# A change to a kernel

A Trainium2 kernel in raw Bass. Each change is traced through the code before it is run; then its result is given, and at the end why.

## The inputs

From the reference program:

~~~python
kernel_name = 'mk_conv_seq_d2_conv_nhwc768_r4_295d19'
~~~

The reference program's inputs, by name, type and shape:

~~~text
x: float32 [1, 48, 48, 192]
L0_conv_qkv_w: float32 [192, 576]
L0_conv_qkv_b: float32 [576]
L0_conv_proj_w: float32 [192, 192]
L0_conv_proj_b: float32 [192]
L0_conv_rel_pos_h: float32 [95, 16]
L0_conv_rel_pos_w: float32 [95, 16]
L0_conv_ln1_g: float32 [192]
L0_conv_ln1_b: float32 [192]
L0_conv_ln2_g: float32 [192]
L0_conv_ln2_b: float32 [192]
L0_conv_mlp_w1: float32 [192, 768]
L0_conv_mlp_b1: float32 [768]
L0_conv_mlp_w2: float32 [768, 192]
L0_conv_mlp_b2: float32 [192]
L1_conv_g1: float32 [192]
L1_conv_be1: float32 [192]
L1_conv_g2: float32 [192]
L1_conv_be2: float32 [192]
L1_conv_w1: float32 [8, 24, 24, 2]
L1_conv_b1: float32 [8, 24, 2]
L1_conv_w2: float32 [8, 24, 24, 2]
L1_conv_b2: float32 [8, 24, 2]
L1_conv_fc1_w: float32 [192, 768]
L1_conv_fc1_b: float32 [768]
L1_conv_fc2_w: float32 [768, 192]
L1_conv_fc2_b: float32 [192]
~~~

## The kernel

This version passes the check below. Parts that the changes do not touch are left out, as marked.

~~~python
from contextlib import ExitStack
import concourse.bass as bass
from concourse import mybir
F32 = mybir.dt.float32
F16 = mybir.dt.float16
ALU = mybir.AluOpType
ACT = mybir.ActivationFunctionType
AX = mybir.AxisListType.X
ds = bass.ds
S = 48
N = S * S
C = 192
C2 = C // 2
NH = 12
HD = C // NH
SCALE = HD ** -0.5
T = 96
NT = N // T
CT = 4
NC = NT // CT
CW = CT * T
HID = 4 * C
HM = HID // 128
KT = N // 128
QW = 2 * CW
# ... lines 26 to 34 left out
OR = 6
# ... lines 36 to 43 left out
KG = 5
# ... lines 45 to 51 left out
EPS = 1e-5
WS = 256.0
# ... lines 54 to 56 left out
def wait_used(eng, sem, count):
    if not (isinstance(count, int) and count <= 0):
        eng.wait_ge(sem, count)
def norm_stats(dve, nc, src, stats, mv, rstd, sem, n):
    dve.nop(nofuse=True)
    for t in range(CT):
        ins = nc.vector.bn_stats(stats[:, t, :], src[:, t, :])
    ins.then_inc(sem["stats"], 1)
    dve.wait_ge(sem["stats"], n + 1)
    dve.nop(nofuse=True)
    for t in range(CT):
        ins = nc.vector.bn_aggr(mv[:, t, :], stats[:, t, :])
    ins.then_inc(sem["mean"], 1)
    dve.wait_ge(sem["mean"], n + 1)
    nc.vector.tensor_scalar(rstd[:, 0, :], mv[:, :, 1], EPS, None, ALU.add).then_inc(sem["var"], 1)
def norm_chunk(dve, nc, src, stats, mv, rstd, dst, sem, n, dst_free, beside_root=lambda: None):
    norm_stats(dve, nc, src, stats, mv, rstd, sem, n)
    beside_root()
    dve.wait_ge(sem["rstd"], n + 1)
    dst_free()
    for t in range(CT):
        ins = nc.vector.tensor_scalar(dst[:, t, :], src[:, t, :], mv[:, t, 0:1], rstd[:, 1, t:t + 1],
                                      ALU.subtract, ALU.mult)
    ins.then_inc(sem["out"], 1)
def norm_root(pool, nc, rstd, sem, n):
    pool.wait_ge(sem["var"], n + 1)
    nc.gpsimd.tensor_tensor(rstd[:, 1, :], rstd[:, 0, :], rstd[:, 2, :], ALU.pow).then_inc(sem["rstd"], 1)
def build(nc, d, out):
    ctx = ExitStack()
    with ctx:
# ... lines 87 to 90 left out
        def norm_sems(name):
            return {k: sem(f"{name}_{k}") for k in ("stats", "mean", "var", "rstd", "out")}
        kq_d = nc.dram_tensor("kq_d", (2, 2, C, N), F16).ap()
        qw_d = nc.dram_tensor("qw_d", (2, C, N), F16).ap()
# ... lines 95 to 99 left out
        with ExitStack() as r:
            khl = sb("khl", [C2, 2, 4, 2, CW], F16, r)
# ... lines 102 to 111 left out
        gain = [sb(f"gain{i}", [C2, 2]) for i in range(3)]
        shift = [sb(f"shift{i}", [C2, 2]) for i in range(3)]
# ... lines 114 to 128 left out
        xh2 = [sb(f"xh{i}", [T, CT, C]) for i in range(2)]
        stats = sb("stats", [T, CT, 6])
        mv = sb("mv", [T, CT, 2])
        rstd = sb("rstd", [T, 3, CT])
        khlw = sb("khlw", [C2, 2, 2, 2, CW], F16)
# ... lines 134 to 138 left out
        with ExitStack() as r:
            rel = [sb(f"rel{i}", [2 * S, S, S], F32, r) for i in range(2)]
            rel_hi = [sb(f"rel_hi{i}", [2 * S, S, S], F16, r) for i in range(2)]
            xnt = [sb(f"xnt{i}", [C2 + 1, 2, CW], F32, r) for i in range(2)]
            xnk = [sb(f"xnk{i}", [C2 + 1, 2, CW], F32, r) for i in range(2)]
# ... lines 144 to 146 left out
        with ExitStack() as r:
            x1 = sb("x1", [T, NT, C], F32, r)
            xnt_all = sb("xnt_all", [C2, NC, 2, 2, CW], F16, r)
            r3 = sb("r3", [T, NT, C], F32, r)
# ... lines 151 to 166 left out
        with ExitStack() as r:
            v_ext = sb("v_ext", [128, 2, KT, 32], F32, r)
            prob = sb("prob", [128, 4, QW], F32, r)
            o_sb = sb("o_sb", [128, 2, CW], F32, r)
            w_up_f = [sb(f"w_up_f{i}", [C2, 2, HID], F32, r) for i in range(2)]
            w_dn_f = [sb(f"w_dn_f{i}", [128, HM, C], F32, r) for i in range(2)]
        with ExitStack() as r:
            hid_f = sb("hid_f", [128, HM, CW], F32, r)
# ... lines 175 to 183 left out
        hid = sb("hid", [128, HM, 2, CW], F16)
# ... lines 185 to 188 left out
        xnt_f = sb("xnt_f", [C2, 2, CW])
        f_in = sb("f_in", [2 * S, 2, KG * C + FPAD])
        at_t = sb("at_t", [C2 + 1, 2, CW])
        ps = ctx.enter_context(nc.psum_tensor("ps", [128, 8, 512], F32))
# ... lines 193 to 260 left out
        ln2 = norm_sems("ln2")
        t2_ps = sem("t2_ps")
        xn2_ok = sem("xn2_ok")
        up0 = {k: sem(f"mlp0_{k}") for k in ("up_ps", "act", "hi", "lo", "dn_ps", "sum")}
        up1 = {k: sem(f"mlp1_{k}") for k in ("up_ps", "act", "hi", "lo", "dn_ps", "sum")}
# ... lines 266 to 287 left out
        iw_ps = sem("iw_ps")
        x3_ok = sem("x3_ok")
# ... lines 290 to 292 left out
        ln4 = norm_sems("ln4")
        t4_ps = sem("t4_ps")
        xn4_ok = sem("xn4_ok")
# ... lines 296 to 300 left out
        def load(eng, dst, src):
            eng.dma_start(dst, src, allow_slow_non_contiguous=True).then_inc(consts, 16)
            NCONST[0] += 16
        def load_weights(eng):
            load(eng, w_proj[C2:C2 + 1, 1, :], d["L0_conv_proj_b"].rearrange("(o c) -> o c", o=1))
            load(eng, w_proj[0:C2, :, :], d["L0_conv_proj_w"].rearrange("(k p) n -> p k n", p=C2))
            for i, bu in enumerate(("L0_conv_mlp_b1", "L1_conv_fc1_b")):
                load(eng, b_up[i][:, :], d[bu].rearrange("(m p) -> p m", p=128))
            load(eng, gain[1][:, :], d["L0_conv_ln2_g"].rearrange("(k p) -> p k", p=C2))
            load(eng, shift[1][:, :], d["L0_conv_ln2_b"].rearrange("(k p) -> p k", p=C2))
            load(eng, gain[2][:, :], d["L1_conv_g2"].rearrange("(k p) -> p k", p=C2))
            load(eng, shift[2][:, :], d["L1_conv_be2"].rearrange("(k p) -> p k", p=C2))
            for i, nm in enumerate(("L0_conv_mlp_b2", "L1_conv_g1", "L1_conv_be1", "L1_conv_fc2_b")):
# ... lines 314 to 356 left out
        def is_at(n, head):
            return isinstance(n, int) and n == head
        def units_of(n):
            return units(is_at(n, 0), is_at(n, NH - 1))
        def flat(n):
            return [u for x in range(2 * STEPS) for u in units_of(n)[x]]
        before = [("max", 0, k) for k in range(GU)] + [("max", 1, k) for k in range(LEAD)]
# ... lines 364 to 367 left out
        def units_before(n):
            return len(before) + (0 if is_at(n, 0) else n * U_HEAD - 1)
# ... lines 370 to 373 left out
        def ring_slot(n, p, u):
            if is_at(n, NH - 1) and flat(n)[u][:2] == ("out", 1):
                return FREE_BANK
            return (len(before) + (0 if is_at(n, 0) else p * U_HEAD - 1) + u) % RING
# ... lines 378 to 382 left out
        POOL_TILES = 4
# ... lines 384 to 386 left out
        OP_ORDER = [(s, i) for tiles in (range(5), range(5, OT)) for s in (0, 2) for i in tiles]
# ... lines 388 to 400 left out
        def _(sp):
# ... lines 402 to 404 left out
            def load_q96(k, c2):
                cols = slice(2 * c2 * CW, 2 * (c2 + 1) * CW)
                for r, part in enumerate((0, 1, 0)):
                    src = (kq_d[1, part], qw_d[part])[k][:, cols].rearrange("(x m) t -> m x t", m=2 * HD)
                    dst = q96[k][2 * HD * r:2 * HD * (r + 1), :, :, cols].rearrange("p g i t -> p (g i) t")
                    sp.dma_start(dst, src).then_inc(qw_in if k else qh_in[c2], 16)
# ... lines 411 to 418 left out
            def first(dst, src):
                sp.dma_start(dst, src, allow_slow_non_contiguous=True).then_inc(first_in, 16)
# ... lines 421 to 428 left out
            first(gain[0][:, :], d["L0_conv_ln1_g"].rearrange("(k p) -> p k", p=C2))
            first(shift[0][:, :], d["L0_conv_ln1_b"].rearrange("(k p) -> p k", p=C2))
# ... lines 431 to 435 left out
            def store_kq(c, which):
                for i in which:
                    dst = kq_d[i // 2, :, (i % 2) * C2:(i % 2 + 1) * C2, c * CW:(c + 1) * CW]
                    sp.dma_start(dst.rearrange("l p t -> p l t"), khl[:, c % 2, i, :, :])\
                      .then_inc((k_out if i < 2 else q_rows_out)[c % 2], 16)
            for c in range(NC):
# ... lines 442 to 454 left out
                for i in range(2):
                    dst = qw_d[:, i * C2:(i + 1) * C2, c * CW:(c + 1) * CW]
# ... lines 457 to 462 left out
            def load_c(n, p, step=None):
                parts = [(qc[p][0:HD, :], kq_d[1, 0:1, ds(n * HD, HD), :]),
                         (kc[p][0:HD, :], kq_d[0, 0:1, ds(n * HD, HD), :])]
                for ab in range(2):
                    parts.append((qc[p][HD + ab * S:HD + (ab + 1) * S, :], rel_d[ab, ds(n, 1), :, 0, :]))
                for i, (dst, src) in enumerate(parts):
                    if step is not None:
                        sp.wait_ge(s_ps, step + i)
                    sp.dma_start(dst, src.rearrange("o p t -> (o p) t")).then_inc(c_in[p], 16)
            def load_k(n, p, step=None):
                for r, part in enumerate((0, 0, 1)):
# ... lines 474 to 478 left out
            def load_qv(n, q, b, step=None):
# ... lines 480 to 485 left out
                for r, part in enumerate((0, 1, 0)):
                    sp.dma_start(qv[r * HD:(r + 1) * HD, b, 0, :],
                                 kq_d[1, part, ds(n * HD, HD), q * QW:(q + 1) * QW]).then_inc(q_rows_in[b], 16)
                parts = []
                for i in range(3):
                    r = 3 * HD
                    parts.append((v3[r:r + 2 * R3, i, :, :], rows(0, i)))
                    r += 2 * R3
                    parts.append((v3[r:r + 2 * R3, :, i, :], rows(1, i)))
                for i, (dst, src) in enumerate(parts):
                    if step is not None:
                        wait_used(sp, s_ps, step + i + 1)
                    sp.dma_start(dst, src).then_inc(qv_in[b], 16)
# ... lines 499 to 505 left out
            def period(n, p):
                last = is_at(n, NH - 1)
                for q in range(1, NQ):
# ... lines 509 to 513 left out
                    if q == 2 and not last and not is_at(n, NH - 2):
                        load_c(n + 2, p, step + M_STEP)
                    if is_at(n, 0):
                        store_rel(3, i0=q - 1, i1=q, done=q_cols)
                    if is_at(n, 1):
                        load_mlp(q - 1, step + M_STEP + 3)
                    if is_at(n, 2) and q == 1:
                        load_weights(sp)
                    if is_at(n, 2) and q == 2:
                        load_transforms(sp)
                    if is_at(n, 3):
                        load_filters(sp, q - 1)
                    if is_at(n, 4) and q == 1:
# ... lines 527 to 531 left out
                if is_at(n, 0):
                    store_rel(3, i0=NQ - 1, done=q_cols)
                    sp.wait_ge(q_cols, LATE_STORES)
            def store_rel(s, cols=slice(0, N), i0=0, i1=H3, done=None):
                first_head = 2 * H3 * (s // 2)
                heads = rel_d[s % 2, first_head + 2 * i0:first_head + 2 * i1]
                for hl in range(2):
                    sp.dma_start(heads[:, :, hl, cols].rearrange("(i e) r t -> (e r) i t", e=2),
                                 stage[STAGE_OF[s]][hl][:, i0:i1, cols]).then_inc(done or q_out[s // 2], 16)
# ... lines 541 to 549 left out
            def load_first_c():
                for dst, src in ((qc, kq_d[1]), (kc, kq_d[0])):
                    sp.dma_start(dst[0][0:HD, :], src[0, 0:HD, :]).then_inc(c_in[0], 16)
# ... lines 553 to 557 left out
            store_rel(0, slice(0, N // 2))
            sp.wait_ge(op_lo, op_done(0, OT - 1))
            sp.dma_start(qc[0][HD:HD + S, :], stage[0][0][0:S, 0, :]).then_inc(c_in[0], 16)
            store_rel(0, slice(N // 2, N))
            sp.wait_ge(op_lo, op_done(1, OT - 1))
            sp.dma_start(qc[0][HD + S:HD + 2 * S, :], stage[2][0][0:S, 0, :]).then_inc(c_in[0], 16)
            store_rel(1, i0=0, i1=1, done=q_first)
# ... lines 565 to 570 left out
            store_rel(1, i0=1, done=q_rest)
            store_rel(2, slice(0, N // 2))
            sp.wait_ge(op_lo, op_done(3, OT - 1))
            sp.wait_ge(m_out, 16)
            store_rel(2, slice(N // 2, N))
# ... lines 576 to 601 left out
            def block0(c, more):
                if more:
                    load_xr(c + 1)
                if not is_at(c, 0):
# ... lines 606 to 622 left out
            f_load(0)
            f_load(1)
            for g in range(G):
                if g + 2 < G:
                    sp.wait_ge(fh_ps, g + 1)
                    f_load(g + 2)
                if g > 0:
                    f_store(g - 1)
# ... lines 631 to 637 stand in the diff
                sp.dma_start(out[c * CW:(c + 1) * CW, :].rearrange("(j p) c -> p j c", p=128), y_o[:, :, :])\
# ... lines 639 to 645 stand in the diff
                  .then_inc(x3t_in[c % 2], 16)
            def block1(c, more):
                if c + 2 < NC:
                    load_u2(c + 2)
                if not is_at(c, 0):
                    store_out(c - 1)
                if more:
                    to_wide_tiles(c + 1)
# ... lines 654 to 660 left out
        def _(pool):
            nc.gpsimd.memset(rstd[:, 2, :], -0.5).then_inc(exponent, 1)
# ... lines 663 to 676 left out
            norm_root(pool, nc, rstd, ln1, 0)
            norm_root(pool, nc, rstd, ln1, 1)
# ... lines 679 to 683 left out
            pool.wait_ge(ln1["rstd"], 2)
# ... lines 685 to 687 left out
            nc.gpsimd.tensor_scalar(half_of[:, 0:1], mask[:, 0:1], -1.0, 1.0, ALU.mult, ALU.add).then_inc(halves, 1)
            for c in range(NC):
                if c + 2 < NC:
                    norm_root(pool, nc, rstd, ln1, c + 2)
# ... lines 692 to 711 left out
            def split_weights(k):
                m, i, down = k // 4, k // 2 % 2, k % 2
                f, pair = (w_dn_f[i], w_dn[i]) if down else (w_up_f[i], w_up[i])
                hi, lo = (pair[:, 0, :, :], pair[:, 1, :, :]) if down else (pair[:, :, 0, :], pair[:, :, 1, :])
                if m == 0:
                    pool.wait_ge(w_mlp_in, 64)
                    nc.gpsimd.tensor_scalar(f[:, :, :], f[:, :, :], WS, None, ALU.mult).then_inc(w_scaled, 1)
# ... lines 719 to 722 left out
                else:
                    nc.gpsimd.tensor_tensor(lo, f[:, :, :], hi, ALU.subtract).then_inc(w_pair, 1)
# ... lines 725 to 745 left out
            def lo_of_hidden(c, sems, tiles=range(HM)):
                for m in tiles:
                    pool.wait_ge(sems["hi"], c * HM + m + 1)
                    nc.gpsimd.tensor_tensor(hid[:, m, 1, :], hid_f[:, m, :], hid[:, m, 0, :],
                                            ALU.subtract).then_inc(sems["lo"], 1)
            def bias_into(c, row, norm, done):
                pool.wait_ge(norm["out"], c + 1)
                x1_c = x1[:, ds(c * CT, CT), :]
                nc.gpsimd.tensor_tensor(x1_c, x1_c, rows[0:T, row:row + 1, :].to_broadcast([T, CT, C]),
                                        ALU.add).then_inc(done, 1)
            def block0(c, more):
                lo_of_hidden(c, up0, range(POOL_TILES))
                if more:
                    norm_root(pool, nc, rstd, ln2, c + 1)
                    bias_into(c + 1, 0, ln2, x1b_ok)
                if not is_at(c, 0):
                    if not more:
                        pool.wait_ge(up0["lo"], NC * HM)
                    skip(c - 1)
                if more:
                    norm_root(pool, nc, rstd, ln3, c)
                else:
                    for a in range(2):
                        pool.wait_ge(ln3["var"], NC + a)
                        nc.gpsimd.tensor_tensor(rstd[:, 1, a:CT:2], rstd[:, 0, a:CT:2], rstd[:, 2, a:CT:2],
                                                ALU.pow).then_inc(ln3["rstd"], 1)
            def skip(c):
                pool.wait_ge(h1_ok, c + 1 if c + 1 < NC else NC + 1)
                nc.gpsimd.tensor_tensor(r3[:, ds(c * CT, CT), :], h1[:, :, :], y_sb[:, :, :],
                                        ALU.add).then_inc(r3_ok, 1)
            norm_root(pool, nc, rstd, ln2, 0)
            bias_into(0, 0, ln2, x1b_ok)
            chunks(block0)
            skip(NC - 1)
            for b in range(2):
                nc.gpsimd.memset(f_in[:, b, KG * C:KG * C + FPAD], 0.0)
            nc.gpsimd.tensor_copy(f_b2[:, :, :, :], f_b2s[:, :].rearrange("p (g c) -> p g c", g=FG).unsqueeze(2)
                                  .to_broadcast([FP, FG, KG, FC])).then_inc(f_b2_ok, 1)
            nc.gpsimd.memset(f_a[:, 2 * FN:2 * FN + FPAD], 0.0).then_inc(f_pads, 1)
            def bias_into_wide(c):
                pool.wait_ge(x3t_in[c % 2], 16 * (c // 2 + 1))
                x = x3t[:, c % 2, :, :]
# ... lines 788 to 797 stand in the diff
            act.wait_ge(exponent, 1)
            nc.scalar.activation(table_in[:, :], rstd[:, 2, :], ACT.Copy)
            act.wait_ge(first_in, FIRST)
            nc.scalar.activation(w_qkv[0:C2, :, C:2 * C], w_qkv[0:C2, :, C:2 * C], ACT.Copy, scale=SCALE)
            nc.scalar.activation(w_qkv[C2:C2 + 1, 1, C:2 * C], w_qkv[C2:C2 + 1, 1, C:2 * C], ACT.Copy,
                                 scale=SCALE).then_inc(wk_ok, 1)
            def in_key_order(x):
                return x.rearrange("p (j a b) -> p a j b", j=3, b=R3)
            def gain_bias(c):
                act.wait_ge(t1_ps, c + 1)
                wait_used(act, v_ps, c - 1)
                for k in range(2):
                    ins = nc.scalar.activation(xnt[c % 2][0:C2, k, :], ps[0:C2, k, 0:CW], ACT.Identity,
                                               bias=shift[0][:, k:k + 1], scale=gain[0][:, k:k + 1])
                ins.then_inc(xnt_ok, 1)
                for k in range(2):
                    ins = nc.scalar.activation(in_key_order(xnk[c % 2][0:C2, k, :]),
                                               ps[0:C2, k, 0:CW].rearrange("p (a j b) -> p a j b", j=3, b=R3),
                                               ACT.Identity, bias=shift[0][:, k:k + 1],
                                               scale=gain[0][:, k:k + 1])
# ... lines 818 to 822 left out
            def table(i, e):
                act.wait_ge(rel_pair, i + 1)
                act.wait_ge(halves, 2)
                nc.scalar.activation(stat[i][:, :, e * S:(e + 1) * S], rel_hi[i][:, :, :], ACT.Copy,
                                     scale=half_of[:, e:e + 1]).then_inc(stat_done, 1)
            def high_parts(c, which):
                for j in which:
                    act.wait_ge(kq_ps, 4 * c + j + 1)
                    nc.scalar.activation(khl[:, c % 2, KQ_ORDER[j], 0, :], ps[0:C2, 2 + KQ_ORDER[j], 0:CW],
# ... lines 832 to 846 left out
            for tile, (s, i) in enumerate(OP_ORDER):
# ... lines 848 to 851 left out
            act.dma_start(m_d[0].rearrange("(k t) -> k t", t=128), mneg[:, :]).then_inc(m_out, 16)
            act.wait_ge(m_out, 16)
            act.dma_start(qv[QR:QR + 1, 0, :, :],
                          m_d[0:1, :].unsqueeze(1).to_broadcast([1, NV, QW])).then_inc(qv_in[0], 16)
            act.wait_ge(q_first, 32)
            act.wait_ge(q_rest, 32)
            def attn_transposed(c, bank=4):
                act.wait_ge(at_ps, c + 1)
# ... lines 860 to 872 stand in the diff
                    act.wait_ge(s_ps, n * STEPS + s + 1)
                    if not (is_at(n, 0) and s < 4):
                        act.wait_ge(pv_ps, n * PAIRS + (s - 4) // 2 + 1)
                    nc.scalar.activation(prob[:, s4(p, s), :].rearrange("p (a b) -> p a b", a=2),
                                         ps[:, 3 + 2 * (s % 2):5 + 2 * (s % 2), 0:CW],
                                         ACT.Exp).then_inc(p_ok, 1)
                    if s == 1 and not is_at(n, 0):
                        out_group(n - 1, 1 - p, NQ - 1)
                    elif s % GS == 1 and s > 1:
                        out_group(n, p, s // GS - 1)
                    if is_at(n, NH - 1):
                        if s == AT_SLOT // 2 + 1:
                            attn_transposed(0, 0)
                        if s == NORM_SLOT // 2 + 1:
                            norm_transposed(0, 0, t2_ps, xn2_ok, 0)
            def out_group(n, p, q):
# ... lines 889 to 892 left out
                elif q == 1 and not is_at(n, 0):
                    act.wait_ge(unit_ps, units_to(n, "out", -1))
                elif q == 0 and not is_at(n, 0):
                    act.wait_ge(unit_ps, units_to(n - 1, "out", 1))
                nc.scalar.activation(o_sb[:, par, :], ps[:, 7, 0:CW], ACT.Copy).then_inc(o_ok, 1)
# ... lines 898 to 903 left out
            for layer in range(2):
                ins = nc.scalar.activation(f_w[FR:FP, layer, :, 0, 0:FC], f_w[FR:FP, layer, :, 0, 0:FC], ACT.Copy,
                                           scale=-1.0)
# ... lines 907 to 910 left out
            def gelus(c, i, sems, between):
                wait_used(act, sems["lo"], c * HM)
                def hi(m):
                    act.wait_ge(sems["act"], c * HM + m + 1)
                    nc.scalar.activation(hid[:, m, 0, :], hid_f[:, m, :], ACT.Copy).then_inc(sems["hi"], 1)
                for m in range(HM):
# ... lines 917 to 919 left out
                    nc.scalar.activation(hid_f[:, m, :], ps[:, m % 2, 0:CW], ACT.Gelu,
                                         bias=b_up[i][:, m:m + 1], scale=1 / WS).then_inc(sems["act"], 1)
# ... lines 922 to 931 left out
            def block0(c, more):
                gelus(c, 0, up0, lambda: attn_transposed(c + 1) if more else None)
                if more:
                    norm_transposed(c + 1, 0, t2_ps, xn2_ok)
# ... lines 936 to 958 left out
            for g in range(G):
                act.wait_ge(f1_ps, g + 1)
                wait_used(act, f2_ps, g)
                for j in range(FG):
                    w = KG * S
                    ins = nc.scalar.activation(f_a[:, j * w:(j + 1) * w],
                                               ps[0:FP, 2 + j // 2, j % 2 * w:(j % 2 + 1) * w],
                                               ACT.Relu, bias=f_b1[:, j:j + 1])
# ... lines 967 to 972 left out
            def block1(c, more):
                gelus(c, 1, up1, lambda: None)
                if more:
                    norm_transposed(c + 1, 1, t4_ps, xn4_ok)
            norm_transposed(0, 1, t4_ps, xn4_ok)
            chunks(block1)
        @block.tensor
        def _(pe):
            def mm(o, l, r, start=True, stop=True):
                return nc.tensor.matmul(o, l, r, start=start, stop=stop)
            def mm_quarters(bank, w, l, r):
                for c in range(0, 128, 32):
                    ins = nc.tensor.matmul(ps[c:c + 32, bank, 0:w], l[:, c:c + 32], r, start=True, stop=True,
                                           tile_position=(0, c))
                return ins
# ... lines 988 to 996 stand in the diff
            pe.wait_ge(first_in, FIRST)
            def transpose_chunk(c):
                pe.wait_ge(ln1["out"], c + 1)
                wait_used(pe, xnk_ok, c)
                transposes(xh2[c % 2], 0).then_inc(t1_ps, 1)
            def warm_up(count):
                for _ in range(count):
                    mm(ps[:, 7, 0:128], ident[:, :], ident[:, :])
# ... lines 1005 to 1009 left out
            for c in range(NC):
# ... lines 1011 to 1013 left out
                for j, i in enumerate(KQ_ORDER):
# ... lines 1015 to 1021 left out
                    mm(ps[0:C2, 2 + i, 0:CW], w_qkv[0:C2, 0, col:col + C2], xn[0:C2, 0, :], stop=False)
                    mm(ps[0:C2, 2 + i, 0:CW], w_qkv[:, 1, col:col + C2], xn[:, 1, :],
# ... lines 1024 to 1034 left out
            def op_tile(s, i):
# ... lines 1036 to 1038 left out
                for j in range(OR):
                    r, bank = OR * i + j, ps[0:2 * S, 2 * (tile % 4) + j // 3, 0:9 * S]
                    if s % 2 == 0:
                        x = q96[0][:, g, :, r * S:(r + 1) * S]
                        o = bank.rearrange("p (n y) -> p n y", n=H3)[:, :, (j % 3) * S:(j % 3 + 1) * S]
                    else:
                        x = q96[1][:, g, :, :].rearrange("p i (b w h) -> p (i b) w h", b=NC, w=S)[:, :, r, :]
                        o = bank.rearrange("p (y x z) -> p y x z", y=3, z=8)[:, j % 3, :, :]
# ... lines 1047 to 1056 left out
            def ring_unit(n, p, unit, count, slot):
# ... lines 1058 to 1060 left out
                if kind == "max" and is_at(n, 0) and group == NQ and k == 0:
# ... lines 1062 to 1064 left out
                if not (isinstance(count, int) and count < RING):
                    ends = is_at(n, NH - 1) and kind == "out" and group > 0
# ... lines 1067 to 1085 left out
            def attn_transposed(c, bank=4):
                if c > 1:
                    pe.wait_ge(unit_ok, U_ALL)
                wait_used(pe, xn2_ok, 2 * c)
                transposes(attn[:, c * CT:(c + 1) * CT, :], bank).then_inc(at_ps, 1)
            def project(c, bank=6):
                pe.wait_ge(att_ok, c + 1)
                for t in range(CT):
                    for k in range(2):
                        ins = mm(ps[0:T, bank + t // 2, (t % 2) * C:(t % 2 + 1) * C],
# ... lines 1096 to 1103 stand in the diff
            pe.wait_ge(v_one, 1)
            pe.wait_ge(onehot_k_in[0], 80)
            pe.wait_ge(sel_in, 16)
            def scores(n, p, s, j):
                k0, q = (s % GS) * 128, s // GS
                if j == 0 and (s >= 2 or not is_at(n, 0)):
                    pe.wait_ge(p_ok, n * STEPS + s - 1)
                v = (2 - s % GS // 6) * 3 + 2 - s % 3
# ... lines 1112 to 1114 left out
                ins = mm_quarters(3 + 2 * (s % 2) + j, CW, ka[0:QR + 1, p, k0:k0 + 128],
                                  qv[0:QR + 1, (p + q) % 2, v, j * CW:(j + 1) * CW])
                if j == 1:
                    ins.then_inc(s_ps, 1)
            def values(n, p, s):
                q = s // GS
                pe.wait_ge(p_ok, n * STEPS + s + 2)
                if s % GS == 0 and not (is_at(n, 0) and q == 0):
                    pe.wait_ge(o_ok, n * NQ + q)
                for e in range(2):
                    for j in range(2):
                        r = 32 * (2 * e + j)
                        ins = nc.tensor.matmul(ps[r:r + 32, 7, 0:CW], v_ext[:, p, (s + e) % GS, :],
                                               prob[:, s4(p, s + e), j * CW:(j + 1) * CW],
# ... lines 1129 to 1131 left out
            def period(n, p):
                at, u = units_of(n), 0
                if is_at(n, 1):
                    pe.wait_ge(onehot_k_in[1], 80)
                pe.wait_ge(k_in[p], 48 * ((n // 2) + 1))
                def slot_units(x):
                    nonlocal u
                    if is_at(n, NH - 1):
                        if x == AT_SLOT:
                            pe.wait_ge(unit_ok, units_before(n) + u)
                            attn_transposed(0, 0)
                        if x == PROJECT_SLOT:
                            pe.wait_ge(at_one, 1)
# ... lines 1145 to 1151 stand in the diff
                for s in range(0, STEPS, 2):
                    scores(n, p, s, 0)
                    scores(n, p, s, 1)
                    slot_units(2 * s)
                    scores(n, p, s + 1, 0)
                    slot_units(2 * s + 1)
                    scores(n, p, s + 1, 1)
                    slot_units(2 * s + 2)
                    if s == 0 and not is_at(n, 0):
# ... lines 1161 to 1175 left out
            def up(c, i, sems, before_tile):
                x = chunk_of(xnt_all, c)
                def hi_products(m):
                    wait_used(pe, sems["act"], c * HM + m - 1 if m > 1 or not is_at(c, 0) else 0)
                    for k in range(2):
                        for part in range(2):
                            mm(ps[:, m % 2, 0:CW], w_up[i][:, k, part, m * 128:(m + 1) * 128], x[:, k, 0, :],
                               start=(k == 0 and part == 0), stop=False)
                def lo_products(m):
                    for k in range(2):
                        ins = mm(ps[:, m % 2, 0:CW], w_up[i][:, k, 0, m * 128:(m + 1) * 128], x[:, k, 1, :],
# ... lines 1187 to 1199 left out
            def down(c, i, sems, half_way):
                W, late = (T, (1, 3)) if i == 0 else (128, (1,))
                def hi_products(t, tiles):
                    for m in tiles:
                        for part in range(2):
                            mm(down_tile(t), hid[:, m, 0, t * W:(t + 1) * W], w_dn[i][:, part, m, :],
                               start=(m == 0 and part == 0), stop=False)
                def lo_products(t):
                    for m in range(HM):
                        ins = mm(down_tile(t), hid[:, m, 1, t * W:(t + 1) * W], w_dn[i][:, 0, m, :],
                                 start=False, stop=(m == HM - 1))
                    return ins
                apart = i == 0 and c == NC - 1
                def down_tile(t):
                    return ps[0:W, (4 if apart and t in late else 2) + t // 2, (t % 2) * C:(t % 2 + 1) * C]
                wait_used(pe, sems["sum"], c)
                for tiles in (range(HM - 2), range(HM - 2, HM - 1), range(HM - 1, HM)):
                    pe.wait_ge(sems["hi"], c * HM + tiles.stop)
                    for t in (0, 2):
                        hi_products(t, tiles)
                if i == 1:
                    half_way()
                pe.wait_ge(sems["lo"], (c + 1) * HM)
                for t in (0, 2):
                    ins = lo_products(t)
                if apart:
                    ins.then_inc(sems["dn_ps"], 1)
                if i == 0:
                    half_way()
                for t in late:
                    hi_products(t, range(HM))
                    ins = lo_products(t)
                ins.then_inc(sems["dn_ps"], 1)
# ... lines 1233 to 1238 left out
            def block0(c, more):
                def project_next():
                    if is_at(c, 0):
# ... lines 1242 to 1244 left out
                up(c, 0, up0, {2: lambda: attn_transposed(c + 1), 4: project_next} if more else {})
                if is_at(c, 0):
                    pe.wait_ge(unit_ok, U_ALL)
                down(c, 0, up0, lambda: norm_transposed(c + 1, ln2, t2_ps) if more else None)
                if c > 0:
                    if more:
# ... lines 1251 to 1257 left out
            for a in range(2):
# ... lines 1259 to 1261 left out
                stay_awake((12, 44)[a], 0, hid[:, 0, 0, :])
# ... lines 1263 to 1275 left out
            def layer1(g):
                pe.wait_ge(fx_ok, g + 1)
                wait_used(pe, fa_ok, g)
                for j in range(FG):
                    cols = slice(j % 2 * KG * S, (j % 2 + 1) * KG * S)
                    ins = mm(ps[0:FP, 2 + j // 2, cols],
                             f_w[:, 0, j, :, :].rearrange("p r c -> p (r c)")[:, 0:FP], f_x[:, j // 2, cols])
# ... lines 1283 to 1298 left out
            def inverse(g):
                pe.wait_ge(fo_ok, g + 1)
                wait_used(pe, fu_ok, g)
                for a in range(2):
                    if g == G - 1:
                        pe.wait_ge(fo_ok, G + a)
                    ins = mm(ps[0:2 * S, 6 + a, 0:FN], dft_hi[:, :], f_o[:, a, :])
                    if g == G - 1 and a == 0:
                        ins.then_inc(fi_ps, 1)
                ins.then_inc(fi_ps, 1)
# ... lines 1309 to 1313 left out
            for g in range(G):
                layer1(g)
                if g + 1 < G:
                    transform(g + 1)
                if g > 0:
                    inverse(g - 1)
                layer2(g)
            stay_awake(4, 3, hid[:, 0, 0, :])
            inverse(G - 1)
# ... lines 1323 to 1342 stand in the diff
        def _(dve):
            def norm1(c):
                dve.wait_ge(x_in[c % 2], 16 * (c // 2 + 1))
                norm_chunk(dve, nc, xin2[c % 2], stats, mv, rstd, xh2[c % 2], ln1, c,
                           lambda: wait_used(dve, t1_ps, c - 1))
            norm1(0)
            norm1(1)
            def table_parts(i):
                dve.wait_ge(rel_h16, i + 1)
                dve.wait_ge(halves, 1)
                nc.vector.scalar_tensor_tensor(out=rel_hi[i][:, :, :], in0=rel_hi[i][:, :, :],
                                               scalar=mask[:, 2:3], in1=rel[i][:, :, :],
                                               op0=ALU.mult, op1=ALU.add).then_inc(rel_pair, 1)
            for c in range(NC):
# ... lines 1357 to 1360 left out
                for j, i in enumerate(KQ_ORDER):
                    dve.wait_ge(kq_hi, 4 * c + j + 1)
                    lo, hi, x = khl[:, c % 2, i, 1, :], khl[:, c % 2, i, 0, :], ps[0:C2, 2 + i, 0:CW]
                    nc.vector.tensor_tensor(lo, x, hi, ALU.subtract).then_inc(kq_lo, 1)
# ... lines 1365 to 1370 left out
            for tile, (s, i) in enumerate(OP_ORDER):
                dve.wait_ge(op_hi, tile + 1)
                (out_hi, out_lo), x = operand_tiles(s, i)
                nc.vector.tensor_tensor(out_lo, x, out_hi, ALU.subtract).then_inc(op_lo, 1)
# ... lines 1375 to 1377 left out
            def lo_of_input(c, i):
                dve.wait_ge(x_hi, i * NC + c + 1)
                x = chunk_of(xnt_all, c)
                nc.vector.tensor_tensor(x[:, :, 1, :], xnt_f[:, :, :], x[:, :, 0, :], ALU.subtract).then_inc(x_lo, 1)
            def projected(c, bank=6, beside_root=lambda: None):
                dve.wait_ge(pr_ps, c + 1)
                dve.wait_ge(xr_in, 16 * (c + 1))
                x1_c = x1[:, ds(c * CT, CT), :]
                nc.vector.tensor_tensor(x1_c.rearrange("p (a b) c -> p a (b c)", a=2), ps[0:T, bank:bank + 2, 0:2 * C],
                                        xin[:, :, :].rearrange("p (a b) c -> p a (b c)", a=2),
                                        ALU.add).then_inc(x1_ok, 1)
                dve.wait_ge(x1_ok, c + 1)
                norm_chunk(dve, nc, x1_c, stats, mv, rstd, xh2[0], ln2, c,
                           lambda: wait_used(dve, t2_ps, c), beside_root)
            def ring_unit(n, p, unit, count, slot):
# ... lines 1393 to 1395 left out
                if kind == "max":
                    if k == 0:
                        wait_used(dve, mx_red, 0 if is_at(n, 0) and group < NQ else n * NQ + group - 2)
# ... lines 1399 to 1404 left out
                elif kind == "mt":
                    if not (is_at(n, 0) and group == 0):
                        dve.wait_ge(m_out, 16 * (n * NQ + group))
                    nc.vector.tensor_scalar(mneg[:, :], ps[0:GT, slot, 0:128], -1.0, None,
                                            ALU.mult).then_inc(unit_ok, 1)
                else:
# ... lines 1411 to 1417 left out
                    nc.vector.tensor_tensor(a.rearrange("p (h t) c -> p h t c", h=2), o[:, :, :, 0:HD],
                                            r.unsqueeze(3).to_broadcast([T, 2, CT, HD]),
                                            ALU.mult).then_inc(unit_ok, 1)
            def period(n, p):
                for u, unit in enumerate(flat(n)):
                    if is_at(n, NH - 1) and unit[:2] == ("out", 1):
                        projected(0, 0)
                    ring_unit(n, p, unit, units_before(n) + u, ring_slot(n, p, u))
            for u, unit in enumerate(before):
# ... lines 1427 to 1437 left out
            def mlp_sum(c, sems, res_ok, free):
# ... lines 1439 to 1441 left out
                nc.vector.scalar_tensor_tensor(out=y_sb[:, :, :].rearrange("p (a b) c -> p a (b c)", a=2),
                                               in0=ps[0:T, 2:4, 0:2 * C], scalar=1 / WS,
                                               in1=x1[:, ds(c * CT, CT), :].rearrange("p (a b) c -> p a (b c)", a=2),
                                               op0=ALU.mult, op1=ALU.add).then_inc(sems["sum"], 1)
            def lo_of_hidden(c, sems, tiles):
                for m in tiles:
                    dve.wait_ge(sems["hi"], c * HM + m + 1)
                    nc.vector.tensor_tensor(hid[:, m, 1, :], hid_f[:, m, :], hid[:, m, 0, :],
                                            ALU.subtract).then_inc(sems["lo"], 1)
            def last_norm():
                x1_c = x1[:, (NC - 1) * CT:NC * CT, :]
                dve.wait_ge(x1b_ok, NC)
                dve.wait_ge(r3_ok, NC - 1)
                for a in range(2):
                    dve.wait_ge(up0["dn_ps"], NC + a)
                    nc.vector.scalar_tensor_tensor(out=y_sb[:, a:CT:2, :], in0=ps[0:T, 2 + 2 * a:4 + 2 * a, a * C:(a + 1) * C],
                                                   scalar=1 / WS, in1=x1_c[:, a:CT:2, :],
                                                   op0=ALU.mult, op1=ALU.add).then_inc(up0["sum"], 1)
                    dve.wait_ge(up0["sum"], NC + a)
                    dve.nop(nofuse=True)
                    for t in (a, a + 2):
                        ins = nc.vector.bn_stats(stats[:, t, :], y_sb[:, t, :])
                    ins.then_inc(ln3["stats"], 1)
                    dve.wait_ge(ln3["stats"], NC + a)
                    dve.nop(nofuse=True)
                    for t in (a, a + 2):
                        ins = nc.vector.bn_aggr(mv[:, t, :], stats[:, t, :])
                    ins.then_inc(ln3["mean"], 1)
                    dve.wait_ge(ln3["mean"], NC + a)
                    nc.vector.tensor_scalar(rstd[:, 0, a:CT:2], mv[:, a:CT:2, 1], EPS, None,
                                            ALU.add).then_inc(ln3["var"], 1)
                    for t in (a, a + 2):
                        ins = nc.vector.scalar_tensor_tensor(out=xh2[1][:, t, :], in0=y_sb[:, t, :],
                                                             scalar=mv[:, t, 0:1], in1=rows[0:T, 1, :],
                                                             op0=ALU.subtract, op1=ALU.mult)
                    ins.then_inc(h1_mul, 1)
                    dve.wait_ge(h1_mul, NC + a)
                    dve.wait_ge(ln3["rstd"], NC + a)
                    dve.wait_ge(fw_ps, NC - 1)
                    for t in (a, a + 2):
                        ins = nc.vector.scalar_tensor_tensor(out=h1[:, t, :], in0=xh2[1][:, t, :],
                                                             scalar=rstd[:, 1, t:t + 1], in1=rows[0:T, 2, :],
                                                             op0=ALU.mult, op1=ALU.add)
                    ins.then_inc(h1_ok, 1)
            def block0(c, more):
                tiles = range(POOL_TILES, HM)
                if more:
                    projected(c + 1, 6, lambda: lo_of_hidden(c, up0, tiles))
                    lo_of_input(c + 1, 0)
                else:
                    lo_of_hidden(c, up0, tiles)
# ... lines 1493 to 1496 left out
                norm_stats(dve, nc, y_sb, stats, mv, rstd, ln3, c)
                for t in range(CT):
                    ins = nc.vector.scalar_tensor_tensor(out=xh2[1][:, t, :], in0=y_sb[:, t, :], scalar=mv[:, t, 0:1],
                                                         in1=rows[0:T, 1, :], op0=ALU.subtract, op1=ALU.mult)
                ins.then_inc(h1_mul, 1)
                dve.wait_ge(h1_mul, c + 1)
                dve.wait_ge(ln3["rstd"], c + 1)
                wait_used(dve, fw_ps, c)
                wait_used(dve, r3_ok, c)
                for t in range(CT):
                    ins = nc.vector.scalar_tensor_tensor(out=h1[:, t, :], in0=xh2[1][:, t, :],
                                                         scalar=rstd[:, 1, t:t + 1], in1=rows[0:T, 2, :],
                                                         op0=ALU.mult, op1=ALU.add)
                ins.then_inc(h1_ok, 1)
            chunks(block0)
            def shrink(count, g, h):
                dve.wait_ge(f2_ps, count)
                dve.wait_ge(f_b2_ok, 1)
                nc.vector.tensor_tensor(f_y[:, h, :], ps[0:FP, 4:6, 0:FN][:, h, :],
                                        f_b2[:, :, :, :].rearrange("p (a g) f c -> p a (g f c)", a=2)[:, h, :],
                                        ALU.add).then_inc(fy_ok, 1)
                dve.wait_ge(fy_ok, count)
                nc.vector.tensor_scalar(f_c[:, h, :], f_y[:, h, :], -LAM, LAM, ALU.max, ALU.min).then_inc(fc_ok, 1)
                dve.wait_ge(fc_ok, count)
                wait_used(dve, fi_ps, g)
                nc.vector.tensor_tensor(f_o[:, h, :], f_y[:, h, :], f_c[:, h, :], ALU.subtract).then_inc(fo_ok, 1)
            for g in range(G - 1):
                shrink(g + 1, g, slice(0, 2))
# ... lines 1525 to 1539 stand in the diff
                else:
                    lo_of_hidden(c, up1, range(2))
                lo_of_hidden(c, up1, range(2, HM))
                if more:
                    lo_of_input(c + 1, 1)
                dve.wait_ge(up1["dn_ps"], c + 1)
                dve.wait_ge(x3b_ok, c + 1)
                wait_used(dve, y_out, 16 * c)
                x3 = x3t[:, c % 2, :, :].rearrange("p t c -> p (t c)")
                y = y_o[:, :, :].rearrange("p t c -> p (t c)")
                nc.vector.scalar_tensor_tensor(out=y[:, 0:2 * C], in0=ps[:, 2, 0:2 * C], scalar=1 / WS,
                                               in1=x3[:, 0:2 * C], op0=ALU.mult, op1=ALU.add)
# ... lines 1552 to 1558 stand in the diff
_FLAT = ("L0_conv_qkv_w", "L0_conv_proj_w", "L0_conv_proj_b", "L0_conv_ln1_g", "L0_conv_ln1_b", "L0_conv_ln2_g",
         "L0_conv_ln2_b", "L0_conv_mlp_w1", "L0_conv_mlp_b1", "L0_conv_mlp_w2", "L0_conv_mlp_b2", "L1_conv_g1",
         "L1_conv_be1", "L1_conv_g2", "L1_conv_be2", "L1_conv_fc1_w", "L1_conv_fc1_b", "L1_conv_fc2_w",
         "L1_conv_fc2_b")
def constants():
    import numpy as np
    r = np.arange(S)
    c = {"c_ident": np.eye(128, dtype=np.float32)}
    mask = np.zeros((128, 3), np.float32)
# ... lines 1568 to 1630 left out
~~~

## The check

Each version is built for the chip and then run in the instruction-level simulator with its race detector on. The run must end, and the outputs must be finite and agree with the reference within bounds. A version can fail by a data race, a semaphore race, a deadlock, NaN or inf, wrong values, a read of memory that it has not written, or a refusal by the build. The simulator fills memory that was never written with NaN and refuses most reads of bytes that still belong to an earlier tile. The race detector takes semaphore waits and drains, with what follows from them, as order. Queue order serves between TensorE's matmuls and transposes, except in the row-tile case below; on another engine it does not order a compute instruction's write after an earlier compute instruction's read, whatever the distance. It also counts as data races, when nothing orders them, two engines on one PSUM bank and 32-partition quadrant, reads included; two matmuls from different row tiles of one tiling mode into one bank and quadrant; and two Pool instructions in which different Q7 cores both read or both write the same 16 partitions, the cores being counted from each operand's start partition. A wait on an engine's compute instruction covers its earlier compute instructions. Most reads of SBUF or PSUM bytes last written under another tensor's name are refused, padding included.

## Change 1, to the kernel above

~~~diff
--- before.py
+++ after.py
@@ -631,7 +631,7 @@
             f_store(G - 1)
             sp.wait_ge(fu_out, 32 * G)
             def load_u2(c):
-                wait_used(sp, iw_ps, c)
+                wait_used(sp, iw_ps, c + 1 if c > 0 else 0)
                 sp.dma_start(u_sb[:, :, :], u2_t[:, ds(c * CT, CT), :]).then_inc(u2_in, 16)
             def store_out(c):
                 sp.wait_ge(up1["sum"], c + 1)
@@ -639,7 +639,7 @@
                   .then_inc(y_out, 16)
             def to_wide_tiles(c):
                 rows_c = x3_d[c * CW:(c + 1) * CW, :]
-                sp.wait_ge(x3_ok, c + 1)
+                sp.wait_ge(x3_ok, c + 2)
                 sp.dma_start(rows_c.rearrange("(t p) c -> p t c", p=T), x1[:, ds(c * CT, CT), :]).then_inc(x3_out, 16)
                 sp.wait_ge(x3_out, 16 * (c + 1))
                 sp.dma_start(x3t[:, c % 2, :, :], rows_c.rearrange("(j p) c -> p j c", p=128))\
@@ -788,10 +788,13 @@
                 nc.gpsimd.tensor_tensor(x, x, rows[:, 3:4, :].to_broadcast([128, 3, C]), ALU.add).then_inc(x3b_ok, 1)
             def block1(c, more):
                 if more:
-                    norm_root(pool, nc, rstd, ln4, c + 1)
+                    norm_root(pool, nc, rstd, ln4, c + 2)
                 pool.wait_ge(up1["lo"], (c + 1) * HM)
                 bias_into_wide(c)
-            norm_root(pool, nc, rstd, ln4, 0)
+            for a in range(2):
+                pool.wait_ge(ln4["var"], a + 1)
+                nc.gpsimd.tensor_tensor(rstd[:, 1, 2 * a:2 * a + 2], rstd[:, 0, 2 * a:2 * a + 2],
+                                        rstd[:, 2, 2 * a:2 * a + 2], ALU.pow).then_inc(ln4["rstd"], 1)
             chunks(block1)
         @block.scalar
         def _(act):
@@ -860,13 +863,15 @@
                 wait_used(act, pr_ps, c)
                 nc.scalar.activation(at_t[0:C2, :, :], ps[0:C2, bank:bank + 2, 0:CW], ACT.Copy).then_inc(att_ok, 1)
             def norm_transposed(c, i, ps_sem, done, bank=4):
-                act.wait_ge(ps_sem, c + 1)
                 wait_used(act, x_lo, c + i * NC)
-                for k in range(2):
-                    nc.scalar.activation(xnt_f[:, k, :], ps[0:C2, bank + k, 0:CW], ACT.Identity,
-                                         bias=shift[1 + i][:, k:k + 1], scale=gain[1 + i][:, k:k + 1])\
-                      .then_inc(done, 1)
-                act.wait_ge(done, 2 * c + 2)
+                parts = [slice(0, CW // 2), slice(CW // 2, CW)] if i == 1 and is_at(c, 0) else [slice(0, CW)]
+                for a, cols in enumerate(parts):
+                    act.wait_ge(ps_sem, c + i + a + (0 if i == 1 and is_at(c, 0) else 1))
+                    for k in range(2):
+                        nc.scalar.activation(xnt_f[:, k, cols], ps[0:C2, bank + k - 4 * a, cols], ACT.Identity,
+                                             bias=shift[1 + i][:, k:k + 1], scale=gain[1 + i][:, k:k + 1])\
+                          .then_inc(done, 1)
+                act.wait_ge(done, 2 * (c + i) + 2)
                 nc.scalar.activation(chunk_of(xnt_all, c)[:, :, 0, :], xnt_f[:, :, :], ACT.Copy).then_inc(x_hi, 1)
             def period(n, p):
                 for s in range(STEPS):
@@ -988,9 +993,9 @@
             def stay_awake(count, bank, x):
                 for _ in range(count):
                     mm(ps[:, bank, 0:CW], x[:, 0:128], x[:, 0:CW])
-            def transposes(src, bank):
+            def transposes(src, bank, tiles=range(CT)):
                 for k in range(2):
-                    for t in range(CT):
+                    for t in tiles:
                         ins = nc.tensor.transpose(ps[0:C2, bank + k, t * T:(t + 1) * T],
                                                   src[:, t, k * C2:(k + 1) * C2], ident[0:T, 0:T])
                 return ins
@@ -1096,8 +1101,8 @@
                                  at_t[0:C2 + k, k, t * T:(t + 1) * T], w_proj[0:C2 + k, k, :],
                                  start=(k == 0), stop=(k == 1))
                 ins.then_inc(pr_ps, 1)
-            def norm_transposed(c, norm, done, bank=4):
-                pe.wait_ge(norm["out"], c + 1)
+            def norm_transposed(c, norm, done, halved=0, bank=4):
+                pe.wait_ge(norm["out"], c + 1 + halved)
                 transposes(xh2[0], bank).then_inc(done, 1)
             for u, unit in enumerate(before):
                 ring_unit(0, 0, unit, u, u % RING)
@@ -1145,7 +1150,7 @@
                             project(0, 0)
                         if x == NORM_SLOT:
                             pe.wait_ge(x1_ok, 1)
-                            norm_transposed(0, ln2, t2_ps, 0)
+                            norm_transposed(0, ln2, t2_ps, bank=0)
                     for unit in at[x]:
                         ring_unit(n, p, unit, units_before(n) + u, ring_slot(n, p, u))
                         u += 1
@@ -1323,20 +1328,23 @@
             stay_awake(42, 3, hid[:, 0, 0, :])
             def inverse_w(c):
                 pe.wait_ge(u2_in, 16 * (c + 1))
-                wait_used(pe, x3_ok, c)
+                wait_used(pe, x3_ok, c + 1 if c > 0 else 0)
                 for j in range(2):
                     ins = mm(ps[0:T, 6 + j, 0:2 * C], idft_w[:, :],
                              u_sb[:, 2 * j:2 * j + 2, :].rearrange("p t c -> p (t c)"))
-                ins.then_inc(iw_ps, 1)
+                    if c == 0 or j == 1:
+                        ins.then_inc(iw_ps, 1)
             def block1(c, more):
                 if more:
                     inverse_w(c + 1)
                 up(c, 1, up1, {})
-                down(c, 1, up1, lambda: norm_transposed(c + 1, ln4, t4_ps) if more else None)
+                down(c, 1, up1, lambda: norm_transposed(c + 1, ln4, t4_ps, 1) if more else None)
             pe.wait_ge(fu_ok, G)
             inverse_w(0)
-            stay_awake(30, 3, hid[:, 0, 0, :])
-            norm_transposed(0, ln4, t4_ps)
+            stay_awake(16, 3, hid[:, 0, 0, :])
+            for a in range(2):
+                pe.wait_ge(ln4["out"], a + 1)
+                transposes(xh2[0], 4 - 4 * a, range(2 * a, 2 * a + 2)).then_inc(t4_ps, 1)
             stay_awake(8, 3, hid[:, 0, 0, :])
             chunks(block1)
         @block.vector
@@ -1525,15 +1533,40 @@
             for a in range(2):
                 shrink(G + a, G - 1, slice(a, a + 1))
             dve.wait_ge(r3_ok, NC)
+            def first_inverse():
+                x3_c, r3_c = x1[:, 0:CT, :], r3[:, 0:CT, :]
+                for a in range(2):
+                    tiles = slice(2 * a, 2 * a + 2)
+                    dve.wait_ge(iw_ps, a + 1)
+                    nc.vector.tensor_tensor(x3_c[:, tiles, :], ps[0:T, 6 + a, 0:2 * C].rearrange("p (t c) -> p t c", t=2),
+                                            r3_c[:, tiles, :], ALU.add).then_inc(x3_ok, 1)
+                    dve.wait_ge(x3_ok, a + 1)
+                    dve.nop(nofuse=True)
+                    for t in (2 * a, 2 * a + 1):
+                        ins = nc.vector.bn_stats(stats[:, t, :], x3_c[:, t, :])
+                    ins.then_inc(ln4["stats"], 1)
+                    dve.wait_ge(ln4["stats"], a + 1)
+                    dve.nop(nofuse=True)
+                    for t in (2 * a, 2 * a + 1):
+                        ins = nc.vector.bn_aggr(mv[:, t, :], stats[:, t, :])
+                    ins.then_inc(ln4["mean"], 1)
+                    dve.wait_ge(ln4["mean"], a + 1)
+                    nc.vector.tensor_scalar(rstd[:, 0, tiles], mv[:, tiles, 1], EPS, None, ALU.add).then_inc(ln4["var"], 1)
+                for a in range(2):
+                    dve.wait_ge(ln4["rstd"], a + 1)
+                    for t in (2 * a, 2 * a + 1):
+                        ins = nc.vector.tensor_scalar(xh2[0][:, t, :], x3_c[:, t, :], mv[:, t, 0:1], rstd[:, 1, t:t + 1],
+                                                      ALU.subtract, ALU.mult)
+                    ins.then_inc(ln4["out"], 1)
             def inverse(c, beside_root):
-                dve.wait_ge(iw_ps, c + 1)
+                dve.wait_ge(iw_ps, c + 2)
                 x3_c = x1[:, ds(c * CT, CT), :]
                 nc.vector.tensor_tensor(x3_c.rearrange("p (a b) c -> p a (b c)", a=2), ps[0:T, 6:8, 0:2 * C],
                                         r3[:, ds(c * CT, CT), :].rearrange("p (a b) c -> p a (b c)", a=2),
                                         ALU.add).then_inc(x3_ok, 1)
-                dve.wait_ge(x3_ok, c + 1)
-                norm_chunk(dve, nc, x3_c, stats, mv, rstd, xh2[0], ln4, c,
-                           lambda: wait_used(dve, t4_ps, c), beside_root)
+                dve.wait_ge(x3_ok, c + 2)
+                norm_chunk(dve, nc, x3_c, stats, mv, rstd, xh2[0], ln4, c + 1,
+                           lambda: wait_used(dve, t4_ps, c + 1), beside_root)
             def block1(c, more):
                 if more:
                     inverse(c + 1, lambda: lo_of_hidden(c, up1, range(2)))
@@ -1552,7 +1585,7 @@
                 nc.vector.scalar_tensor_tensor(out=y[:, 2 * C:3 * C], in0=ps[:, 3, 0:C], scalar=1 / WS,
                                                in1=x3[:, 2 * C:3 * C], op0=ALU.mult, op1=ALU.add)\
                   .then_inc(up1["sum"], 1)
-            inverse(0, lambda: None)
+            first_inverse()
             lo_of_input(0, 1)
             chunks(block1)
         assert NCONST[0] == ALL_CONSTS, (NCONST[0], ALL_CONSTS)
~~~

### Trace

**Step 1. Hunks in order.** NC = 24/4 = 6, CT = 4, CW = 384, CW/2 = 192, T = 96.
- SP `load_u2`: wait on `iw_ps` becomes c+1 for c>0. Touches `u_sb`.
- SP `to_wide_tiles`: `x3_ok` wait c+2. Touches `x1`, `x3_d`, `x3t`.
- Pool `block1`: `norm_root` index c+2. The first root is split into two column halves of `rstd`.
- ACT `norm_transposed`: `x_lo` wait first, two column parts for i=1, c=0 (banks 4,5 then 0,1), new counts on `ps_sem` and `done`.
- PE `transposes` gains `tiles`; PE `norm_transposed` gains `halved` before `bank`; the period call now passes `bank=0`.
- PE `inverse_w`: new `x3_ok` count, and an `iw_ps` increment per bank for c=0. `block1` passes halved 1.
- PE prologue: 16 warm matmuls, transposes split over banks 4,5 and 0,1.
- DVE `first_inverse` is new; `inverse(c)` shifts `iw_ps`, `x3_ok`, ln4 and `t4_ps` by one; the call is replaced.

**Step 2. `iw_ps`.** `inverse_w(0)` gives two increments (banks 6, 7), every later one gives one at j==1, so after chunk c the value is c+2. `load_u2(1)` waits 2, both chunk-0 matmuls having read `u_sb`. `load_u2(5)` waits 6, chunk 4 complete. DVE `first_inverse` waits 1 and 2, `inverse(1)` waits 3, `inverse(5)` waits 7. All are exact. Is `c > 0` legal on c? The callers already compute `if c + 2 < NC`, and PE block0 has `if c > 0`, so nothing new is asked of c.

**Step 3. `x3_ok`.** `first_inverse` adds two, `inverse(c)` adds one, giving c+2. `to_wide_tiles(0)` waits 2, so the whole of `x1[:, 0:4]` has landed before the store; for c=5 it waits 7. `inverse_w(1)` waits 2, both banks read; `inverse_w(5)` waits 6, chunk 4 read. In `first_inverse` the DVE reads bank 6 after `iw_ps` 1 while PE may still write bank 7: different banks, and a collision needs the same bank. Bank 6 holds `u_sb[:, 0:2]`, bank 7 holds `u_sb[:, 2:4]`, matching `tiles = slice(2 * a, 2 * a + 2)`.

**Step 4. ln4 family.** stats, mean, var, rstd and out each get two increments from chunk 0. Then `inverse(c)` uses n = c+1: `inverse(1)` waits stats 3, mean 3, rstd 3, and produces the third of stats, mean, var and out. Pool in block1(0) calls `norm_root` with 2, which waits var 3; block1(4) calls it with 6, waiting var 7, and DVE `inverse(5)` has n = 6 and makes the seventh. PE in block1(0) waits `out` c+1+halved = 1+1+1 = 3; block1(4) waits 7. Matched.

**Step 5. `t4_ps` and `xn4_ok`.** PE adds two for chunk 0, then one each. ACT for i=1, c=0 waits 0+1+0+0 = 1 and then 2. For c=1: 1+1+0+1 = 3; for c=5: 7. For i=0: c+0+0+1 = c+1, as it was. `done`: four increments at i=1, c=0, and the wait is 2*(0+1)+2 = 4; c=1 totals 6 and waits 6. i=0 stays at 2c+2. DVE `dst_free` in `inverse(1)` waits `t4_ps` 2, so both halves of `xh2[0]` have been read; `inverse(5)` waits 6. Correct again.

**Step 6. Data races inside `first_inverse`.** Does half 1 overwrite anything half 0 still uses? `stats`, `mv` and `rstd[:, 0, ...]` are written at tiles 2,3 while tiles 0,1 may be read by bn_aggr or Pool: disjoint bytes. Reads after writes on DVE: x1 add then `wait_ge(x3_ok, a + 1)`; bn_stats then the stats wait; bn_aggr then the mean wait; `rstd` row 1 through the `rstd` wait. Earlier readers: `last_norm` waits ln3 mean, `h1_mul` and ln3 rstd, which cover older reads of `stats`, `mv` and `rstd[:, 0]`. Its reads of `rstd[:, 1]` precede the DVE instruction that raises ln4 var, which Pool waits on.
Into `inverse(1)`: it overwrites `mv` only after its own stats wait, which covers the earlier normalising reads; `rstd[:, 0, :]` only after Pool's reads, observed through `ln4["rstd"]` 1 and 2. Pool's rewrite of `rstd[:, 1, :]` follows var 3, later than those reads. PE reads `xh2[0]` tiles 0,1 after out 1 while DVE writes tiles 2,3: disjoint.

**Step 7. Banks 0 and 1, the new PSUM destination.** PE half 1 writes `ps[0:96, 0+k, 192:384]`, and ACT reads `bank + k - 4 * a` = 0+k at cols 192:384: same place. ACT reads banks 4,5 meanwhile, never the pair PE is writing. Who read banks 0,1 before? layer1 uses 2,3, the DVE shrink reads 4:6, inverse uses 6,7; the transform stage is left out, yet its result `f_x` is gated by `pe.wait_ge(fx_ok, g + 1)` for every g, long before. If its evacuation used 0,1, that wait orders it as far as printed lines show.
Who writes next? `up(0, 1)` writes bank 0 at m=0 and bank 1 at m=1, with `wait_used(... 0)` giving no act wait at c=0. Could it catch ACT still reading? Those matmuls read `x[:, k, 0, :]`, which ACT writes after `act.wait_ge(done, 4)`; the wait on `x_hi` must stand in the left-out lines of `up`, and any wait for the chunk's data covers ACT's reads. stay_awake(8) writes bank 3 only.

**Step 8. Banks 4, 5 for chunk 1.** PE `norm_transposed(1)` follows `up(0)`, which had that same data dependence, so ACT's bank 4,5 reads are over. The first use of 4,5 follows `ln4["out"]` 1, a DVE instruction later than the shrink reads.

**Step 9. `xnt_f` and swapped waits.** Chunk 0 writes columns 0:192 and 192:384 of both k: fully covered before the copy. `x_lo` >= 6 at i=1, c=0 was met in layer 0, so moving it ahead blocks nothing. Old reads by ACT's copy precede `x_hi`, then `x_lo`, so they are ordered.

**Step 10. Cycles, shapes, operands.** Chain: PE inverse_w(0), DVE half 0 and half 1, Pool both roots, DVE normalises, PE transposes, ACT, `x_hi`, `lo_of_input(0, 1)`. PE waits only on earlier links; SP's `load_u2(1)` waits 2, already produced. No cycle. Shapes: [96,2,192] everywhere in the add, [96,2] in var and pow. Pool touches SBUF only; DVE takes one PSUM input. The signature change: period uses `bank=0`, block0 passes three arguments, and no printed call gives an old positional bank.

**Step 11. Weighing.** Every counter shift agrees at the first, middle and last trips. The riskiest new access is the transposes and ACT read in banks 0,1 just before `up` reuses them; `act.wait_ge(done, 2 * (c + i) + 2)` ahead of the `x_hi` increment closes it, together with `fx_ok` for the earlier users. No fault found; the forecast is a pass, with the residual doubt in the left-out transform and `up` lines.

Verdict before the run: it passes the check (chance of passing: 88 in 100).

### Result

The version passed the check. It also gave the right result on a Trainium2 chip.

## Why change 1 passed

A near version failed with a data race:

~~~text
PsumBankConflict: PSUM bank conflict (core 0): PE WRITE(ps) and the earlier Activation READ(ps) both use PSUM bank 4, partitions 0-31, and nothing orders them: the earlier instruction is Activation instruction #916 and engine PE is only synchronized with Activation instructions through #915.
Prior Instruction I-4118 : ACT Activation wait:S[t4_ps]>=1 out=[dt.float32@xnt_f_set:[[768, 96], [1, 192]]] in=[dt.float32@ps_set+2048:[[4096, 96], [1, 192]], dt.float32@shift2_set:[[2, 96], [1, 1]], dt.float32@gain2_set:[[2, 96], [1, 1]], 0] func=ActivationFunctionType.Identity  update:S[xn4_ok]++1
[cut]
~~~

From that version to this one:

~~~diff
--- before.py
+++ after.py
@@ -869,5 +869,5 @@
                     act.wait_ge(ps_sem, c + i + a + (0 if i == 1 and is_at(c, 0) else 1))
                     for k in range(2):
-                        nc.scalar.activation(xnt_f[:, k, cols], ps[0:C2, bank + k, cols], ACT.Identity,
+                        nc.scalar.activation(xnt_f[:, k, cols], ps[0:C2, bank + k - 4 * a, cols], ACT.Identity,
                                              bias=shift[1 + i][:, k:k + 1], scale=gain[1 + i][:, k:k + 1])\
                           .then_inc(done, 1)
@@ -1345,5 +1345,5 @@
             for a in range(2):
                 pe.wait_ge(ln4["out"], a + 1)
-                transposes(xh2[0], 4, range(2 * a, 2 * a + 2)).then_inc(t4_ps, 1)
+                transposes(xh2[0], 4 - 4 * a, range(2 * a, 2 * a + 2)).then_inc(t4_ps, 1)
             stay_awake(8, 3, hid[:, 0, 0, :])
             chunks(block1)
~~~

For chunk 0, PE transposes tiles 2,3 while ACT may still be reading the result of tiles 0,1. PE's only wait between the halves is `pe.wait_ge(ln4["out"], a + 1)`, a DVE count, so nothing makes it wait for ACT.

The line that keeps this right is `transposes(xh2[0], 4 - 4 * a, ...)`: half 0 goes to banks 4,5 and half 1 to banks 0,1. ACT follows with `bank + k - 4 * a`.

The near version differs only in those two expressions. It kept both halves in banks 4,5, columns 0:192 and 192:384. Its message names an ACT Identity read at `ps_set+2048`, which is 4 × 512, so bank 4, columns 0 to 191, after `t4_ps>=1`. The PE instruction is cut off; it is likely a half-1 transpose into bank 4, columns 192:384.

Disjoint columns do not help. The rule, in the check and in the Trainium skill's PSUM page, is one bank and 32-partition quadrant. That page also measures the collision on trn2, with error status and wrong reads, so the near version would likely harm a chip run (not run).

In the old kernel one transpose set per chunk went to banks 4,5, and the next came only after `up`.

The trace in hindsight. The forecast was right. Step 7 decided it: PE half 1 writes banks 0,1 and "ACT reads banks 4,5 meanwhile, never the pair PE is writing". That is the very conflict the near version had.

The counts recompute: `iw_ps` and `x3_ok` reach c+2, `done` reaches 4 and then 6, and `t4_ps` is waited at 1, 2, 3 and finally 7.

Step 7 rested on left-out lines of `up` and of the transform stage, and step 8 leaned on the same `up` wait. The pass settles both doubts for the simulator's race check. Step 6 did not ask who last read `xh2[0]`, whose layer 0 reader is a PE transpose; the `iw_ps` waits before `first_inverse` overwrites it cover that.

To carry over. When a PE result is split so that ACT can start on one half early, check that PE's second write goes to another PSUM bank or quadrant, or waits for ACT's read. Disjoint columns of one bank and quadrant are still a conflict.
